# A change to a kernel

A Trainium2 kernel in Tile for eight cores. Each change is traced through the code before it is run; then its result is given, and at the end why.

## The inputs

From the reference program:

~~~python
kernel_name = 'mk_adaln_ffn_d1_seqx_r8_f404a4'
~~~

The reference program's inputs, by name, type and shape, before any split over the cores:

~~~text
x: bfloat16 [128, 32, 512]
cond_128: bfloat16 [128, 128]
fside_S_0: bfloat16 [32]
L0_cond_weight: bfloat16 [32, 8, 9]
L0_cond_c_weight: bfloat16 [32, 128]
L0_ffn_w_gate: bfloat16 [1376, 512]
L0_ffn_w_up: bfloat16 [1376, 512]
L0_ffn_w_down: bfloat16 [512, 1376]
~~~

## The kernel

This version passes the check below.

~~~python
import concourse.bass as bass
import concourse.tile as tile
from concourse import mybir
from concourse.libnrt import PhysicalAddress, get_dma_mask_from_physical
from concourse.replica_groups import logical_to_physical_core_id
BF = mybir.dt.bfloat16
F16 = mybir.dt.float16
F32 = mybir.dt.float32
ALU = mybir.AluOpType
ACTF = mybir.ActivationFunctionType
ET = mybir.EngineType
X = mybir.AxisListType.X
MAGIC = 1536.0
NT = 4
PB = 1280
BLOCKED = (1, 2)
H = 512
INTER = 1376
PADI = 1408
CH = 43
CW = 8 * CH
KT = 11
KA = 6
CORES = ("core_a", "core_b", "hbm")
def input_shard_spec():
    return {
        "x": (CORES, None, None),
        "cond_128": (CORES, None),
        "L0_ffn_w_gate": (CORES, None),
        "L0_ffn_w_up": (CORES, None),
        "L0_ffn_w_down": (CORES, None),
    }
WAVES = [(t, lo, lo + 256) for t in range(3) for lo in (0, 256)]
QUADS = [(t, cb, hb) for t in (3,) for cb in range(2) for hb in range(2)]
NW = 2 + 2 * 4 + len(QUADS)
def kernel(tc, ins, outs):
    nc = tc.nc
    x, cond, fside = ins["x"], ins["cond_128"], ins["fside_S_0"]
    cw, ccw = ins["L0_cond_weight"], ins["L0_cond_c_weight"]
    wg, wu, wd = ins["L0_ffn_w_gate"], ins["L0_ffn_w_up"], ins["L0_ffn_w_down"]
    V, S, P, T = nc.vector, nc.scalar, nc.gpsimd, nc.tensor
    ov = outs[0][:, :, :].rearrange("(r t j) c l -> t (j c) r l", r=8, t=NT)
    with (
        tc.sbuf_pool(name="sb", bufs=1) as sb,
        tc.sbuf_pool(name="work", bufs=2) as wk,
        tc.psum_pool(name="ps", bufs=2) as ps,
    ):
        wl = [sb.tile([128, 8, 2 * 4 * CH], BF, name=f"wl{c}") for c in range(4)]
        wdl = sb.tile([128, 8, KT * 64], BF, name="wdl")
        rx = [sb.tile([128, 8, hi - lo], BF, name=f"rx{i}") for i, (_, lo, hi) in enumerate(WAVES)]
        rt = [sb.tile([128, 8, 256], BF, name=f"rt{t}{cb}") for t in (3,) for cb in range(2)]
        rq = [rt[cb][64 * hb : 64 * hb + 64] for t, cb, hb in QUADS]
        oq = [sb.tile([128, 128], BF, name=f"oq{t}{cb}{hb}") for t, cb, hb in QUADS]
        with (
            tc.collective(
                replica_groups=[list(range(8))],
                shared_outs=[*[w[:] for w in wl], wdl[:], *[r[:] for r in rx], *[r[:] for r in rt]],
                sems=2 + NW,
            ) as cc,
            tc.manual_schedule(engines={ET.PE, ET.DVE, ET.Activation, ET.SP, ET.Pool}),
        ):
            wraw = sb.tile([86, 4, H], BF, name="wraw")
            x3 = sb.tile([96, 16, 520], BF, name="x3")
            wdraw = sb.tile([64, INTER], BF, name="wdraw")
            xt = sb.tile([128, 3, H], BF, name="xt")
            xg = sb.tile([128, 2, 2, 128], BF, name="xg")
            cwr = sb.tile([32, 8, 9], BF, name="cwr")
            condr = sb.tile([16, 128], BF, name="condr")
            ccr = sb.tile([32, 128], BF, name="ccr")
            biasw = sb.tile([128, 32], BF, name="biasw")
            def load_w(eng, w, a, gu):
                eng.dma_start(wraw[:, 2 * gu + a, :], w[86 * a : 86 * a + 86, :])
            def load_x(eng, t, n0, n1):
                eng.dma_start(
                    x3[32 * t : 32 * t + 32, n0:n1, 4 - t : 516 - t],
                    x[n0:n1, :, :].rearrange("n c l -> c n l"),
                )
            idf = sb.tile([128, 128], F32, name="idf")
            gmask = sb.tile([32, 4], F32, name="gmask")
            dummy = sb.tile([128, 1], F32, name="dummy")
            ones = sb.tile([128, 4], BF, name="ones")
            idb = sb.tile([128, 128], BF, name="idb")
            idh = sb.tile([128, 128], F16, name="idh")
            zer = sb.tile([128, H], BF, name="zer")
            load_w(nc.sync, wg, 0, 0)
            load_w(nc.sync, wu, 0, 1)
            nc.sync.dma_start(cwr[:], cw[:, :, :])
            V.memset(zer[:], 0.0)
            for t in range(3):
                rows = slice(32 * t, 32 * t + 32)
                V.memset(x3[rows, :, 0 : 4 - t], 0.0)
                V.memset(x3[rows, :, 516 - t : 520], 0.0)
            V.memset(dummy[:], 0.0)
            V.memset(biasw[:], 0.0)
            V.memset(ones[:], 1.0)
            load_x(nc.sync, 0, 0, 4)
            load_x(nc.sync, 1, 0, 4)
            load_x(nc.sync, 2, 0, 4)
            for n0, n1 in ((4, 8), (8, 12), (12, 16)):
                for t in range(3):
                    load_x(nc.sync, t, n0, n1)
            S.activation(dummy[:], dummy[:], ACTF.Silu)
            P.memset(gmask[:], 1.0)
            P.memset(idf[:], 0.0)
            P.affine_select(
                out=gmask[:], in_=gmask[:], compare_op=ALU.is_ge, fill=0.0, base=0,
                pattern=[[-8, 4]], channel_multiplier=1,
            )
            P.affine_select(
                out=idf[:], in_=idf[:], compare_op=ALU.not_equal, fill=1.0, base=0,
                pattern=[[-1, 128]], channel_multiplier=1,
            )
            P.affine_select(
                out=gmask[:], in_=gmask[:], compare_op=ALU.is_ge, fill=0.0, base=7,
                pattern=[[8, 4]], channel_multiplier=-1,
            )
            nc.gpsimd.dma_start(condr[:], cond[:, :])
            nc.gpsimd.dma_start(ccr[:], ccw[:, :])
            nc.gpsimd.dma_start(biasw[0:1, :], fside[:].rearrange("(a c) -> a c", a=1))
            V.tensor_copy(idb[:], idf[:])
            V.tensor_copy(idh[:], idf[:])
            wam = sb.tile([86, 2, 2], F32, name="wam")
            wsc = sb.tile([86, 2, 2], F32, name="wsc")
            winv = sb.tile([86, 2, 2], F32, name="winv")
            wq16 = sb.tile([86, 4, H], F16, name="wq16")
            wq = sb.tile([86, 4, H], BF, name="wq")
            mine = sb.tile([128, 4, 2, 4, CH], BF, name="mine")
            def w_max(p, gu, eng=V):
                eng.tensor_reduce(
                    wam[:, p, gu : gu + 1], wraw[:, 2 * gu + p, :], axis=X, op=ALU.max, apply_absolute_value=True
                )
            def w_scale(p):
                V.tensor_scalar(wsc[:, p, :], wam[:, p, :], 1.0 / 127.0, 1e-8, op0=ALU.mult, op1=ALU.max)
                V.reciprocal(winv[:, p, :], wsc[:, p, :])
            def w_round(p, gu, eng):
                a = 2 * gu + p
                if eng is S:
                    S.activation(wq16[:, a, :], wraw[:, a, :], ACTF.Copy, bias=MAGIC, scale=winv[:, p, gu : gu + 1])
                else:
                    eng.tensor_scalar(
                        wq16[:, a, :], wraw[:, a, :], winv[:, p, gu : gu + 1], MAGIC, op0=ALU.mult, op1=ALU.add
                    )
            def w_dequant(p, gu, eng):
                a = 2 * gu + p
                eng.tensor_scalar(
                    wq[:, a, :], wq16[:, a, :], -MAGIC, wsc[:, p, gu : gu + 1], op0=ALU.add, op1=ALU.mult
                )
            pws = {}
            def w_transpose(p, gu):
                a = 2 * gu + p
                pw = ps.tile([128, 4, 86], BF, tag="tp", name="pw")
                for k in range(4):
                    T.transpose(pw[:, k, :], wq[:, a, 128 * k : 128 * k + 128], idb[0:86, 0:86])
                pws[p, gu] = pw
            def w_evac(p, gu, hf, copy):
                copy(mine[:, 2 * p + hf, gu, :, :], pws[p, gu][:, :, CH * hf : CH * hf + CH])
            def w_evac2(p, gu, copy):
                src = pws[p, gu][:].rearrange("p k (hf j) -> p hf k j", hf=2)
                copy(mine[:, 2 * p : 2 * p + 2, gu, :, :], src)
            def w_send(*cs):
                for c in cs:
                    cc.remote_dma_broadcast_einops(
                        wl[c][:], mine[:, c].rearrange("p g k j -> p (g k j)"),
                        remote_sem=cc.sems[c], local_sem=cc.sems[6], repeat="R p f -> S p R f",
                    )
                    cc.wait_inc(cc.sems[c], 16, acquire=[wl[c][:]])
            def w_send0(gu):
                cols = slice(4 * CH * gu, 4 * CH * gu + 4 * CH)
                cc.remote_dma_broadcast_einops(
                    wl[0][:, :, cols], mine[:, 0, gu].rearrange("p k j -> p (k j)"),
                    remote_sem=cc.sems[7 * gu], local_sem=cc.sems[6], repeat="R p f -> S p R f",
                )
                cc.wait_inc(cc.sems[7 * gu], 16, acquire=[wl[0][:, :, cols]])
            def keep_warm(n):
                warm = ps.tile([128, H], F32, tag="u", name="warm")
                for _ in range(n):
                    T.matmul(warm[:], zer[:, 0:128], zer[:], start=True, stop=True)
            w3 = sb.tile([96, 3, 32], BF, name="w3")
            wexp = sb.tile([32, 9, 4, 8], BF, name="wexp")
            ctT = sb.tile([128, 48], BF, name="ctT")
            ctx = sb.tile([128, NT], F32, name="ctx")
            p3s = []
            def conv_weights():
                V.tensor_tensor(
                    wexp[:],
                    cwr[:].rearrange("o c t -> o t c").unsqueeze(2).broadcast_to([32, 9, 4, 8]),
                    gmask[:].unsqueeze(1).unsqueeze(3).broadcast_to([32, 9, 4, 8]),
                    op=ALU.mult,
                )
                p3 = ps.tile([96, 3, 32], BF, tag="dn", name="p3")
                for m in range(3):
                    T.transpose(
                        p3[:, m, :], wexp[:, 3 * m : 3 * m + 3].rearrange("o t g c -> o (t g c)"), idb[0:32, 0:32]
                    )
                S.copy(w3[:], p3[:])
            pcs = []
            def context_t():
                pc = ps.tile([128, 48], BF, tag="tp", name="pc")
                T.transpose(pc[:, 0:16], condr[:], idb[0:16, 0:16])
                T.transpose(pc[:, 16:48], ccr[:], idb[0:32, 0:32])
                pcs.append(pc)
            def context_evac():
                S.copy(ctT[:], pcs[0][:])
            def context():
                pctx = ps.tile([128, NT], F32, tag="u", name="pctx")
                cview = ctT[:, 0:16].rearrange("d (t j) -> d j t", j=4)
                for j in range(4):
                    T.matmul(pctx[32 * j : 32 * j + 32, :], ctT[:, 16:48], cview[:, j, :], start=True, stop=False)
                    T.matmul(pctx[32 * j : 32 * j + 32, :], biasw[:], ones[:], start=False, stop=True)
                S.copy(ctx[:], pctx[:])
            xam = sb.tile([128, NT], F32, name="xam")
            sx = sb.tile([128, NT], F32, name="sx")
            epsx = sb.tile([128, NT], F32, name="epsx")
            xinv = sb.tile([128, NT], F32, name="xinv")
            xqT = [sb.tile([128, 4, 128], BF, name=f"xqT{t}") for t in range(NT)]
            xq = [sb.tile([128, H], F16, name=f"xq{t}") for t in range(NT)]
            xc = [sb.tile([128, H], F32, name=f"xc{t}") for t in range(NT)]
            pcvs, pxs = {}, {}
            def conv(t, lo=0, hi=3):
                if lo == 0:
                    pcvs[t] = ps.tile([128, H], F32, tag=("dn", "dn", "g", "dn")[t], name="pcv")
                pcv = pcvs[t]
                for m in range(lo, hi):
                    for j in range(4):
                        T.matmul(
                            pcv[32 * j : 32 * j + 32, :], w3[:, m, :], x3[:, 4 * t + j, 3 * m : 3 * m + 512],
                            start=(m == 0), stop=(m == 2),
                        )
            def x_bias(t):
                S.activation(xc[t][:], pcvs[t][:], ACTF.Identity, bias=ctx[:, t : t + 1])
            def x_max(t):
                V.tensor_reduce(xam[:, t : t + 1], xc[t][:], axis=X, op=ALU.max, apply_absolute_value=True)
            def x_scale(t):
                c1 = slice(t, t + 1)
                V.tensor_scalar(sx[:, c1], xam[:, c1], 1.0 / 127.0, 1e-8, op0=ALU.mult, op1=ALU.max)
            def x_recip(t):
                V.reciprocal(xinv[:, t : t + 1], sx[:, t : t + 1])
            def x_round(t, eng):
                eng.tensor_scalar(xq[t][:], xc[t][:], xinv[:, t : t + 1], MAGIC, op0=ALU.mult, op1=ALU.add)
            def x_round_half(t, i):
                c = slice(256 * i, 256 * i + 256)
                V.tensor_scalar(xq[t][:, c], xc[t][:, c], xinv[:, t : t + 1], MAGIC, op0=ALU.mult, op1=ALU.add)
            def x_transpose_half(t, i):
                px = ps.tile([128, 2, 128], F16, tag="tp", name="pxh")
                for k in range(2):
                    T.transpose(px[:, k, :], xq[t][:, 128 * (2 * i + k) : 128 * (2 * i + k) + 128], idh[:])
                S.activation(xqT[t][:, 2 * i : 2 * i + 2], px[:], ACTF.Copy, bias=-MAGIC)
            def x_transpose(t):
                px = ps.tile([128, 4, 128], F16, tag="tp", name="px")
                for k in range(4):
                    T.transpose(px[:, k, :], xq[t][:, 128 * k : 128 * k + 128], idh[:])
                pxs[t] = px
            def x_evac(t):
                S.activation(xqT[t][:, 0:2], pxs[t][:, 0:2], ACTF.Copy, bias=-MAGIC)
                S.activation(xqT[t][:, 2:4], pxs[t][:, 2:4], ACTF.Copy, bias=-MAGIC)
            dam = sb.tile([64, 1], F32, name="dam")
            dsc = sb.tile([64, 1], F32, name="dsc")
            dinv = sb.tile([64, 1], F32, name="dinv")
            dq16 = sb.tile([64, INTER], F16, name="dq16")
            dq = sb.tile([64, PADI], BF, name="dq")
            dmine = sb.tile([128, KT, 64], BF, name="dmine")
            dam4 = sb.tile([64, 4], F32, name="dam4")
            def d_max4(i):
                V.tensor_reduce(
                    dam4[:, i : i + 1], wdraw[:, CW * i : CW * i + CW], axis=X, op=ALU.max, apply_absolute_value=True
                )
            def d_max():
                V.tensor_reduce(dam[:], dam4[:], axis=X, op=ALU.max)
            def d_scale():
                V.tensor_scalar(dsc[:], dam[:], 1.0 / 127.0, 1e-8, op0=ALU.mult, op1=ALU.max)
                V.reciprocal(dinv[:], dsc[:])
            def d_quant():
                P.tensor_scalar(dq16[:], wdraw[:], dinv[:], MAGIC, op0=ALU.mult, op1=ALU.add)
                P.tensor_scalar(
                    dq[:, 0:INTER].rearrange("p (c r j) -> p c r j", c=4, r=8),
                    dq16[:].rearrange("p (r c j) -> p c r j", c=4, r=8),
                    -MAGIC, dsc[:], op0=ALU.add, op1=ALU.mult,
                )
            def d_send():
                pd = ps.tile([128, KT, 64], BF, tag="dn", name="pd")
                for k in range(KT):
                    T.transpose(pd[:, k, :], kcols(dq, k), idb[0:64, 0:64])
                S.copy(dmine[:], pd[:])
                cc.remote_dma_broadcast_einops(
                    wdl[:], dmine[:].rearrange("p k o -> p (k o)"), remote_sem=cc.sems[4], local_sem=cc.sems[6], repeat="R p f -> S p R f"
                )
                cc.wait_inc(cc.sems[4], 16, acquire=[wdl[:]])
            h = [sb.tile([128, PADI], F32, name=f"h{t}") for t in range(NT)]
            ham = sb.tile([128, NT, 4], F32, name="ham")
            pus, sgs = {}, {}
            def gu_g(c, t):
                wv = wl[c][:].rearrange("p r (g k j) -> p g k r j", g=2, k=4)
                pg = ps.tile([128, CW], F32, tag="g", name="pg")
                for k in range(4):
                    T.matmul(pg[:], xqT[t][:, k, :], wv[:, 0, k], start=(k == 0), stop=(k == 3))
                sg = wk.tile([128, CW], F32, name="sg")
                sgs[c, t] = (pg, sg)
            def gu_silu(c, t):
                pg, sg = sgs[c, t]
                S.activation(sg[:], pg[:], ACTF.Silu, scale=sx[:, t : t + 1])
            def gu_u(c, t, inside=None):
                wv = wl[c][:].rearrange("p r (g k j) -> p g k r j", g=2, k=4)
                pu = ps.tile([128, CW], F32, tag="u", name="pu")
                for k in range(4):
                    if k == 1 and inside:
                        inside()
                    T.matmul(pu[:], xqT[t][:, k, :], wv[:, 1, k], start=(k == 0), stop=(k == 3))
                pus[c, t] = pu
            def gu_mm(c, t):
                gu_g(c, t)
                gu_silu(c, t)
                gu_u(c, t)
            def gu_mul(c, t):
                V.tensor_tensor(h[t][:, CW * c : CW * c + CW], pus[c, t][:], sgs[c, t][1][:], op=ALU.mult)
            def gu_max(c, t):
                V.tensor_reduce(
                    ham[:, t, c : c + 1], h[t][:, CW * c : CW * c + CW], axis=X, op=ALU.max, apply_absolute_value=True
                )
            def gu(c, t):
                gu_mm(c, t)
                gu_mul(c, t)
                gu_max(c, t)
            hscq = sb.tile([128, 2], F32, name="hscq")
            def spread(t):
                for hb in range(2):
                    rows = slice(64 * hb, 64 * hb + 64)
                    for g in range(2):
                        P.tensor_tensor(
                            hscq[64 * g : 64 * g + 64, hb : hb + 1], hs[rows, t : t + 1], sx[rows, t : t + 1],
                            op=ALU.mult,
                        )
            hm = sb.tile([128, NT], F32, name="hm")
            hpre = sb.tile([128, NT], F32, name="hpre")
            hs = sb.tile([128, NT], F32, name="hs")
            hsc = sb.tile([128, NT], F32, name="hsc")
            hinv = sb.tile([128, NT], F32, name="hinv")
            hq = [wk.tile([128, PADI], F16, name="hq") for t in range(NT)]
            hT = {t: sb.tile([128, KT, 128], BF, name=f"hT{t}") for t in (0, 3)}
            hi = [wk.tile([128, PADI], BF, name="hi") for _ in BLOCKED]
            tb = [wk.tile([128, 4, 32, 12], BF, name="tb") for _ in BLOCKED]
            hD = {t: sb.tile([128, 4, 32, 12], BF, name=f"hD{t}") for t in BLOCKED}
            def kcols(ap, k):
                if k == KT - 1:
                    return ap[:, PB:PADI]
                lo = 256 * (k // 2) + k % 2
                return ap[:, lo : lo + 255 : 2]
            def lhs(t, k, b0=0, b1=4):
                if t not in BLOCKED:
                    return hT[t][:, k, 32 * b0 : 32 * b1]
                return hD[t][:].rearrange("p b j k -> p k (b j)")[:, k, 32 * b0 : 32 * b1]
            def h_sub(t):
                n = BLOCKED.index(t)
                V.tensor_scalar(hi[n][:], hq[t][:], MAGIC, 127.0, op0=ALU.subtract, op1=ALU.min)
            def h_blocks(t):
                n = BLOCKED.index(t)
                pairs = tb[n][:].bitcast(F32).rearrange("p q j m -> p m q j")
                V.transpose(pairs[:, 0:5], hi[n][:, 0:PB].bitcast(F32).rearrange("p (m q j) -> p m q j", m=5, q=4))
                V.transpose(tb[n][:, :, :, 10], hi[n][:, PB:PADI].rearrange("p (q j) -> p q j", q=4))
            def h_spread(t, copy, lo, hi):
                n = BLOCKED.index(t)
                for i in range(lo, hi):
                    b, q = i // 4, i % 4
                    to = hD[t][32 * q : 32 * q + 32, b].rearrange("i j k -> i (j k)")
                    frm = tb[n][32 * b : 32 * b + 32, q].rearrange("i j k -> i (j k)")
                    copy(to.bitcast(F32), frm.bitcast(F32))
            def h_pre(t):
                c1 = slice(t, t + 1)
                V.tensor_reduce(hm[:, c1], ham[:, t, 0:3], axis=X, op=ALU.max)
                V.tensor_scalar(hpre[:, c1], hm[:, c1], 1.0 / 127.0, epsx[:, c1], op0=ALU.mult, op1=ALU.max)
            def h_scale(t):
                c1 = slice(t, t + 1)
                V.tensor_scalar(hs[:, c1], ham[:, t, 3:4], 1.0 / 127.0, hpre[:, c1], op0=ALU.mult, op1=ALU.max)
                if t == NT - 1:
                    spread(t)
                V.reciprocal(hinv[:, c1], hs[:, c1])
            Q1, Q2 = 768, PADI
            def h_round(t):
                c1 = slice(t, t + 1)
                if t < NT - 1:
                    V.tensor_tensor(hsc[:, c1], hs[:, c1], sx[:, c1], op=ALU.mult)
                if t == 1:
                    half = PADI // 2
                    S.activation(hq[t][:, half:], h[t][:, half:], ACTF.Copy, bias=MAGIC, scale=hinv[:, c1])
                    P.tensor_scalar(hq[t][:, 0:half], h[t][:, 0:half], hinv[:, c1], MAGIC, op0=ALU.mult, op1=ALU.add)
                    return
                if t < NT - 1:
                    S.activation(hq[t][:, Q1:Q2], h[t][:, Q1:Q2], ACTF.Copy, bias=MAGIC, scale=hinv[:, c1])
                    V.tensor_scalar(hq[t][:, 0:Q1], h[t][:, 0:Q1], hinv[:, c1], MAGIC, op0=ALU.mult, op1=ALU.add)
                    return
                S.activation(hq[t][:, Q1:Q2], h[t][:, Q1:Q2], ACTF.Copy, bias=MAGIC, scale=hinv[:, c1])
                for a, b in ((0, 256), (256, Q1)):
                    V.tensor_scalar(hq[t][:, a:b], h[t][:, a:b], hinv[:, c1], MAGIC, op0=ALU.mult, op1=ALU.add)
            pts = {}
            def h_transpose(t):
                tags = ("tp", "tp")
                for i, (lo, hi) in enumerate(((0, KA), (KA, KT))):
                    pt = ps.tile([128, KA, 128], F16, tag=tags[i], name="pt")
                    for k in range(lo, hi):
                        T.transpose(pt[:, k - lo, :], kcols(hq[t], k), idh[:])
                    pts[t, i] = pt
            def h_evac_a(t):
                V.tensor_scalar(hT[t][:, 0:KA, :], pts[t, 0][:], MAGIC, 127.0, op0=ALU.subtract, op1=ALU.min)
            def h_evac_b(t):
                S.activation(hT[t][:, KA:KT, :], pts[t, 1][:, 0 : KT - KA, :], ACTF.Copy, bias=-MAGIC)
            PIECES = ((0, 1), (1, 3), (3, 6), (6, 9), (9, 11))
            def h_transpose_last(t):
                for i, (lo, hi) in enumerate(PIECES):
                    pt = ps.tile([128, hi - lo, 128], F16, tag=("tp", "tp", "u", "u", "g")[i], name="ptl")
                    for k in range(lo, hi):
                        T.transpose(pt[:, k - lo, :], kcols(hq[t], k), idh[:])
                    pts[t, i] = pt
            def h_evac_last(t):
                for i, (lo, hi) in enumerate(PIECES):
                    if i in (1, 2, 4):
                        V.tensor_scalar(hT[t][:, lo:hi, :], pts[t, i][:], MAGIC, 127.0, op0=ALU.subtract, op1=ALU.min)
                    else:
                        S.activation(hT[t][:, lo:hi, :], pts[t, i][:], ACTF.Copy, bias=-MAGIC)
            dv = wdl[:].rearrange("p r (k o) -> p k r o", k=KT)
            dns = {}
            def down_mm(w, lo, hi):
                t, base, end = WAVES[w]
                if lo == base:
                    dns[w] = ps.tile([128, end - base], F32, tag="dn", name="dn")
                for k in range(KT):
                    T.matmul(
                        dns[w][:, lo - base : hi - base], lhs(t, k), dv[:, k, lo // 64 : hi // 64, :],
                        start=(k == 0), stop=(k == KT - 1),
                    )
            def down(w):
                t, lo, hi = WAVES[w]
                down_mm(w, lo, hi)
                down_out(w)
            def down_out(w):
                t, lo, hi = WAVES[w]
                dn = dns[w]
                V.scalar_tensor_tensor(
                    rx[w][:, 0, :], dn[:], hsc[:, t : t + 1], xt[:, t, lo:hi], op0=ALU.mult, op1=ALU.add
                )
            def down_q(i):
                t, cb, hb = QUADS[i]
                dn = ps.tile([128, 128], F32, tag=("dn", "g")[i // 2], name="dnq")
                for k in range(KT):
                    for g in range(2):
                        o = 4 * cb + 2 * g
                        T.matmul(
                            dn[64 * g : 64 * g + 64, :], lhs(t, k, 2 * hb, 2 * hb + 2),
                            dv[:, k, o : o + 2, :], start=(k == 0), stop=(k == KT - 1),
                        )
                V.scalar_tensor_tensor(
                    oq[i][:], dn[:], hscq[:, hb : hb + 1], xg[:, cb, hb, :],
                    op0=ALU.mult, op1=ALU.add,
                )
                wave(
                    [(rq[i][:, :, 128 * g : 128 * g + 128], oq[i][64 * g : 64 * g + 64, :]) for g in range(2)],
                    rq[i], ov[t][64 * hb : 64 * hb + 64, :, 256 * cb : 256 * cb + 256],
                )
            def gather(w):
                t, lo, hi = WAVES[w]
                n = 128 if t == 0 else 64
                for p in range(0, 128, n):
                    land = rx[w][p : p + n, :, :]
                    wave([(land, land[:, 0, :])], land, ov[t][p : p + n, :, lo:hi])
            def wsem(w):
                return cc.sems[(0, 7, 1, 2, 3, 5)[w] if w < 6 else 2 + w]
            pending, sent_parts = [], []
            def wave(parts, land, dest):
                pending.append((len(sent_parts), parts, land, dest))
                sent_parts.append(len(parts))
            def flush():
                sent = cc.sems[6]
                last = pending[-1][0] == NW - 1
                for arm in tc.SwitchCoreId([ET.Pool, ET.SP], n=128):
                    rank = arm.logical % 8
                    base = arm.logical - rank
                    for w, parts, land, dest in pending:
                        sem = wsem(w)
                        if rank == 0:
                            if len(parts) > 1:
                                for to, frm in parts:
                                    P.tensor_copy(to[:, 0, :], frm)
                            total = 0
                            for r in range(1, 8):
                                ph = logical_to_physical_core_id(base + r)
                                total += get_dma_mask_from_physical(ph, int(arm)).bit_count()
                            cc.wait_inc(sem, total * len(parts), acquire=[land[:, 1:8, :]])
                            nc.sync.dma_start(dest, land)
                        else:
                            ph = logical_to_physical_core_id(base)
                            dst = PhysicalAddress.from_phys(ph)
                            mask = get_dma_mask_from_physical(int(arm), ph)
                            for to, frm in parts:
                                cc.remote_dma(
                                    to[:, rank, :], frm, remote_sem=sem, local_sem=sent,
                                    pid=dst.pnc, routing_id=dst.rid, dma_engine_mask=mask,
                                )
                    if rank and last:
                        cc.wait_inc(sent, sum(sent_parts) * mask.bit_count(), block_collective=True)
                pending.clear()
            keep_warm(7)
            w_max(0, 0)
            conv_weights()
            keep_warm(1)
            w_max(0, 1)
            w_scale(0)
            w_round(0, 0, V)
            w_round(0, 1, V)
            w_dequant(0, 0, V)
            w_dequant(0, 1, V)
            conv(0, 0, 1)
            context_t()
            context_evac()
            conv(0, 1, 3)
            context()
            x_bias(0)
            w_transpose(0, 0)
            w_evac(0, 0, 0, V.tensor_copy)
            w_send0(0)
            w_transpose(0, 1)
            w_evac(0, 1, 0, V.tensor_copy)
            w_send0(1)
            V.memset(wraw[:, 1:4:2, 0:2], 0.0)
            load_w(nc.sync, wg, 1, 0)
            load_w(nc.sync, wu, 1, 1)
            conv(1)
            x_max(0)
            w_evac(0, 0, 1, V.tensor_copy)
            x_bias(1)
            x_scale(0)
            w_evac(0, 1, 1, V.tensor_copy)
            w_send(1)
            nc.gpsimd.dma_start(wdraw[:], wd[:, :])
            conv(2)
            x_bias(2)
            x_recip(0)
            x_round(0, V)
            V.memset(xt[:, :, 0:2], 0.0)
            nc.sync.dma_start(xt[:], x[0:12, :, :].rearrange("(t j) c l -> (j c) t l", t=3))
            conv(3, 0, 2)
            x_max(1)
            x_transpose_half(0, 0)
            x_transpose_half(0, 1)
            conv(3, 2, 3)
            x_bias(3)
            x_scale(1)
            x_recip(1)
            x_round(1, V)
            x_max(2)
            x_scale(2)
            x_recip(2)
            gu_g(0, 0)
            x_max(3)
            x_round(2, P)
            x_scale(3)
            x_recip(3)
            x_round(3, P)
            x_transpose(1)
            x_evac(1)
            gu_silu(0, 0)
            gu_u(0, 0)
            w_max(1, 0)
            gu_mul(0, 0)
            w_max(1, 1)
            gu_g(0, 1)
            x_transpose(2)
            x_evac(2)
            gu_silu(0, 1)
            gu_u(0, 1)
            gu_max(0, 0)
            w_scale(1)
            gu_mul(0, 1)
            d_max4(0)
            w_round(1, 0, P)
            w_round(1, 1, P)
            w_dequant(1, 0, P)
            w_dequant(1, 1, P)
            V.memset(dq[:, INTER:PADI], 0.0)
            for t in range(NT):
                P.memset(h[t][:, INTER:PADI], 0.0)
            for b in tb:
                P.memset(b[:, :, :, 11:12], 0.0)
            gu_g(0, 2)
            x_transpose(3)
            x_evac(3)
            gu_silu(0, 2)
            gu_u(0, 2)
            gu_max(0, 1)
            gu_mul(0, 2)
            d_max4(1)
            gu_mm(0, 3)
            gu_max(0, 2)
            gu_mul(0, 3)
            gu_mm(1, 0)
            w_transpose(1, 0)
            w_transpose(1, 1)
            w_evac2(1, 0, V.tensor_copy)
            w_evac2(1, 1, V.tensor_copy)
            w_send(2, 3)
            d_max4(2)
            gu_mul(1, 0)
            gu_max(0, 3)
            d_max4(3)
            gu_mm(1, 1)
            gu_mul(1, 1)
            d_max()
            gu_max(1, 0)
            d_scale()
            d_quant()
            gu_mm(1, 2)
            gu_max(1, 1)
            gu_mul(1, 2)
            V.tensor_scalar(epsx[:], xinv[:], 1e-8, None, op0=ALU.mult)
            gu_mm(1, 3)
            gu_max(1, 2)
            gu_mul(1, 3)
            gu_mm(2, 0)
            gu_max(1, 3)
            gu_mul(2, 0)
            gu_max(2, 0)
            gu_g(3, 0)
            gu_silu(3, 0)
            gu_u(3, 0, inside=d_send)
            h_pre(0)
            gu_mul(3, 0)
            gu_max(3, 0)
            gu_mm(2, 1)
            h_scale(0)
            h_round(0)
            gu_mul(2, 1)
            gu_max(2, 1)
            gu_mm(3, 1)
            h_transpose(0)
            h_evac_a(0)
            h_evac_b(0)
            h_pre(1)
            gu_mul(3, 1)
            gu_max(3, 1)
            h_scale(1)
            for g in range(2):
                for cb in range(2):
                    lo = 256 * cb + 128 * g
                    nc.gpsimd.dma_start(
                        xg[64 * g : 64 * g + 64, cb],
                        x[12:16, :, lo : lo + 128].rearrange("(h j) c l -> (j c) h l", h=2),
                    )
            gu_mm(2, 2)
            h_round(1)
            gu_mul(2, 2)
            gu_max(2, 2)
            gu_mm(3, 2)
            h_sub(1)
            gu_mul(3, 2)
            h_pre(2)
            h_blocks(1)
            h_spread(1, P.tensor_copy, 0, 4)
            h_spread(1, S.copy, 8, 11)
            gu_max(3, 2)
            h_scale(2)
            down(0)
            h_round(2)
            cc.wait_inc(cc.sems[6], 6 * nc.gpsimd.remote_dma_broadcast_local_sem_inc, block_collective=True)
            gather(0)
            flush()
            h_spread(1, P.tensor_copy, 4, 8)
            h_spread(1, S.copy, 11, 16)
            down(1)
            h_sub(2)
            gather(1)
            flush()
            gu_mm(2, 3)
            h_blocks(2)
            h_spread(2, P.tensor_copy, 0, 5)
            gu_mul(2, 3)
            h_spread(2, V.tensor_copy, 13, 16)
            gu_g(3, 3)
            gu_silu(3, 3)
            gu_u(3, 3)
            h_spread(2, S.copy, 5, 13)
            down(2)
            gather(2)
            gu_mul(3, 3)
            gu_max(2, 3)
            down(3)
            gather(3)
            flush()
            h_pre(3)
            gu_max(3, 3)
            h_scale(3)
            down(4)
            gather(4)
            h_round(3)
            down(5)
            gather(5)
            h_transpose_last(3)
            h_evac_last(3)
            for i in range(4):
                down_q(i)
            flush()
~~~

## The check

Each version is built for the chip and then run in the instruction-level simulator with its race detector on. The run must end, and the outputs must be finite and agree with the reference within bounds. A version can fail by a data race, a semaphore race, a deadlock, NaN or inf, wrong values, a read of memory that it has not written, or a refusal by the build. The simulator fills memory that was never written with NaN and refuses most reads of bytes that still belong to an earlier tile. Tile gives a tile its slot at its first write; tiles of one tag take their slots in the order in which the code first writes them, while other ready work may be reordered; a deadlock over slots is found when the kernel is built.

## Change 1, to the kernel above

~~~diff
--- before.py
+++ after.py
@@ -276,11 +276,19 @@
                     dq16[:].rearrange("p (r c j) -> p c r j", c=4, r=8),
                     -MAGIC, dsc[:], op0=ALU.add, op1=ALU.mult,
                 )
+            tbd = sb.tile([64, 4, 32, 12], BF, name="tbd")
+            def d_blocks():
+                pairs = tbd[:].bitcast(F32).rearrange("p q j m -> p m q j")
+                V.transpose(pairs[:, 0:5], dq[:, 0:PB].bitcast(F32).rearrange("p (m q j) -> p m q j", m=5, q=4))
+                V.transpose(tbd[:, :, :, 10], dq[:, PB:PADI].rearrange("p (q j) -> p q j", q=4))
+            def d_spread(copy, lo, hi):
+                for i in range(lo, hi):
+                    b, q = i // 4, i % 4
+                    copy(
+                        dmine[32 * q : 32 * q + 32, :, 32 * b : 32 * b + 32],
+                        tbd[32 * b : 32 * b + 32, q, :, 0:KT].rearrange("i j k -> i k j"),
+                    )
             def d_send():
-                pd = ps.tile([128, KT, 64], BF, tag="dn", name="pd")
-                for k in range(KT):
-                    T.transpose(pd[:, k, :], kcols(dq, k), idb[0:64, 0:64])
-                S.copy(dmine[:], pd[:])
                 cc.remote_dma_broadcast_einops(
                     wdl[:], dmine[:].rearrange("p k o -> p (k o)"), remote_sem=cc.sems[4], local_sem=cc.sems[6], repeat="R p f -> S p R f"
                 )
@@ -597,28 +605,33 @@
             w_send(2, 3)
             d_max4(2)
             gu_mul(1, 0)
-            gu_max(0, 3)
             d_max4(3)
+            d_max()
+            d_scale()
+            d_quant()
             gu_mm(1, 1)
             gu_mul(1, 1)
-            d_max()
+            gu_max(0, 3)
             gu_max(1, 0)
-            d_scale()
-            d_quant()
             gu_mm(1, 2)
+            gu_mul(1, 2)
             gu_max(1, 1)
-            gu_mul(1, 2)
             V.tensor_scalar(epsx[:], xinv[:], 1e-8, None, op0=ALU.mult)
             gu_mm(1, 3)
+            gu_mul(1, 3)
+            d_blocks()
+            gu_g(2, 0)
+            gu_silu(2, 0)
+            d_spread(P.tensor_copy, 0, 3)
+            d_spread(S.copy, 3, 6)
+            d_spread(V.tensor_copy, 6, 8)
+            d_send()
+            gu_u(2, 0)
             gu_max(1, 2)
-            gu_mul(1, 3)
-            gu_mm(2, 0)
-            gu_max(1, 3)
             gu_mul(2, 0)
             gu_max(2, 0)
-            gu_g(3, 0)
-            gu_silu(3, 0)
-            gu_u(3, 0, inside=d_send)
+            gu_mm(3, 0)
+            gu_max(1, 3)
             h_pre(0)
             gu_mul(3, 0)
             gu_max(3, 0)
~~~

### Trace

1. The diff, hunk by hunk.
 - Hunk 1 adds `tbd` ([64,4,32,12] BF), `d_blocks` (two VectorE transposes of `dq` into `tbd`) and `d_spread` (block copies into `dmine`). It drops from `d_send` the PSUM tile `pd` (tag "dn"), 11 PE transposes and `S.copy(dmine)`.
 - Hunk 2 moves `d_max`, `d_scale` and `d_quant` ahead of `gu_mm(1, 1)` and reorders several `gu_max`/`gu_mul`. `d_send` moves from inside `gu_u(3, 0)` to between `gu_silu(2, 0)` and `gu_u(2, 0)`. The semaphores touched are `sems[4]` and `sems[6]`.

2. Space. `tbd` costs 4·32·12·2 = 3072 B per partition. The large tiles are: `wl` 22016, `wdl` 11264, `rx` 24576, `rt` 8192, `x3` 16640, `h` 22528, `xc` 8192, and about 20160 in the work pool. With the rest the sum is near 190 KB, against about 208 KiB usable (212992 B). It fits.

3. Does the transpose give the layout the broadcast expects? The old form was dmine[p, k, o] = dq[o, kcols(k)[p]], where `lo = 256 * (k // 2) + k % 2` with step 2. As fp32, `dq[:, 0:PB]` holds 640 words, split m=5, q=4, j=32. Word (m,q,j) holds bf16 columns 256m+64q+2j and the next one. After the 32×32 block transpose, tbd[32b+i, q, j, 2m+s] = dq[32b+j, 256m+2(32q+i)+s]. That is kcols(2m+s) at p = 32q+i. For k=10, `dq[:, PB:PADI]` gives column 1280+32q+i. Both agree with the old form.

4. `d_spread` by hand.
 - i=0: b=0, q=0, dmine[0:32, :, 0:32] from tbd[0:32, 0].
 - i=3: b=0, q=3, dmine[96:128, :, 0:32] from tbd[0:32, 3].
 - i=7: b=1, q=3, dmine[96:128, :, 32:64] from tbd[32:64, 3].
 The ranges 0–3, 3–6 and 6–8 cover all eight blocks once. Source and destination are both [32, 11, 32] after `i k j`. Every byte of `dmine` is written.

5. Is any unwritten byte read? Column 11 of `tbd` is never written, and no memset covers it. The read is `0:KT`, columns 0 to 10; fp32 pairs m=0..4 write 0–9 and the bf16 transpose writes 10. The pad `dq[:, INTER:PADI]` is zeroed by `V.memset(dq[:, INTER:PADI], 0.0)` earlier. No NaN arises here.

6. Operand legality. All the new copies go from SBUF to SBUF, starting at partitions 0, 32, 64 or 96, with partitions in dim 0 only. GpSimd touches no PSUM. Each copy has one tensor input, so the quadrant hang with two SBUF inputs does not apply.

7. Quantization order. `d_max4(0)` to `d_max4(2)` are already emitted, and `d_max4(3)` now stands directly before `d_max()`; `d_scale` and `d_quant` follow. `dam4` is whole when it is read.

8. Are the maxima kept? Columns (0,3), (1,0), (1,1), (1,2), (1,3) and (2,0) are each still present once. `h_pre(0)` reads `ham[:, 0, 0:3]`, and `gu_max(0,0)`, `(1,0)` and `(2,0)` all precede it. `epsx` also precedes it.

9. Could slots deadlock? Tag "dn" loses `pd`, so `down(0)` simply follows the conv tiles. Writing sg(2,0) needs sg(1,2) released by `gu_mul(1, 2)`, which VectorE issues before `d_blocks`. pg(2,0) needs pg(1,2), released by its silu. pu(2,0) needs pu(1,2), released by the same multiply. `d_blocks` waits only on `d_quant` and earlier VectorE work. No cycle forms.

10. The removed block also carried an ordering. Before, the broadcast of `dmine` depended on PE transposes issued inside `gu_u(3, 0)`, after `gu_g(3, 0)` and the first `gu_u(3, 0)` matmul. The Trainium skill's TensorE page states that matmuls start and complete in program order. PE had by then read `wl[0]` to `wl[3]`, so the waits on `sems[0]`, `[7]`, `[1]`, `[2]` and `[3]` that acquire them had been met before this core's `wdl` broadcast left.

11. Does anything need that order? `wsem` reuses semaphores: `(0, 7, 1, 2, 3, 5)[w]`. Wave 4, the first half of `gather(3)`, increments rank 0's `sems[3]` from ranks 1 to 7. On rank 0 the same semaphore counts the `wl[3]` broadcast: `cc.wait_inc(cc.sems[c], 16, acquire=[wl[c][:]])` with c=3. For the reuse to be ordered, a sender must know that rank 0 has passed that wait, or that the increments which the wait counts have landed. A sender reaches wave 4 only after `down` reads `wdl`, which needs rank 0's `d_send`. That broadcast is the link from rank 0 back to the senders.

12. What precedes rank 0's `d_send` now? `dmine` is written by Pool, ScalarE and VectorE copies.
 - The ScalarE copies follow `gu_silu(2, 0)`, which needs `gu_g(2, 0)`, so `wl[2]` and `sems[2]` are covered.
 - The VectorE work follows `gu_mul(1, 3)`, which covers `wl[0]` and `wl[1]`, hence `sems[0]`, `[7]` and `[1]`.
 - The first reader of `wl[3]` is `gu_g(3, 0)`, in `gu_mm(3, 0)`, issued after `d_send` and `gu_u(2, 0)`. Nothing that `dmine` depends on reads `wl[3]`.

13. Does another line close `sems[3]`? The wait on `sems[6]` for 6 increments counts this core's own sends: two `w_send0`, `w_send(1)`, `w_send(2, 3)` and `d_send` make 6, unchanged. It tells a sender about its own outgoing data, not about rank 0's wait. A sender's own `wl[3]` shows that rank 0 sent, not that rank 0 received all eight shares.

14. One escape remains. If `cc.wait_inc` holds the Pool queue at its place in `w_send(2, 3)`, Pool would pass the `sems[3]` wait before issuing `d_send`, and the order would survive. Which engine carries a plain `wait_inc` is not shown. The printed calls lean the other way: plain waits name an `acquire` range, as if tied to its reader, and only the special ones carry `block_collective=True`.

15. If the wait sits with the reader, rank 0 may still be waiting for `sems[3]` ≥ 16 from late `wl[3]` shares while a fast rank's wave 4 increments arrive. Different increments could then meet one wait. In practice the distance is long, but no dependency enforces it.

16. Weighing. Layout, coverage, memory and slots hold. The riskiest change is the earlier `d_send`, which no longer follows the first use of `wl[3]`, while `sems[3]` is reused by wave 4. The forecast is a semaphore race on `sems[3]`; a pass remains possible if plain waits sit on the Pool queue.

Verdict before the run: it fails with a semaphore race (chance of passing: 41 in 100).

### Result

The version failed with a semaphore race.

~~~text
concourse.bass_interp.WorkerRaceCondition: Worker process crashed during simulation: 1 (exit code 1)
Worker 1 raised bass_rust.SemaphoreRace: core 3 (I-1133) increments semaphore 104:collective_3_88 from 16 to 32 and is ordered neither after PE (I-4021)'s wait for it >= 16 nor after core 5 (I-499) (incremented it to 2), core 7 (I-499) (incremented it to 4), core 1 (I-499) (incremented it to 6), core 0 (I-499) (incremented it to 8), core 6 (I-499) (incremented it to 10), core 4 (I-499) (incremented it to 12), core 3 (I-499) (incremented it to 14), core 2 (I-499) (incremented it to 16), which that wait counted: on hardware it may land first and be what that wait saw instead.
~~~

## Trying a fix

Steps 11, 12 and 15 found it. PE (I-4021) waits for sems[3] >= 16, the eight I-499 shares of 2 filling wl[3]; core 3's I-1133, 16 to 32, is likely wave 4. Rank 0's wdl broadcast must again depend on its first wl[3] read.

~~~diff
--- before.py
+++ after.py
@@ -624,4 +624,6 @@
             gu_silu(2, 0)
             d_spread(P.tensor_copy, 0, 3)
+            gu_g(3, 0)
+            gu_silu(3, 0)
             d_spread(S.copy, 3, 6)
             d_spread(V.tensor_copy, 6, 8)
@@ -631,5 +633,5 @@
             gu_mul(2, 0)
             gu_max(2, 0)
-            gu_mm(3, 0)
+            gu_u(3, 0)
             gu_max(1, 3)
             h_pre(0)
~~~

The ScalarE copies into dmine now follow gu_silu(3, 0), which waits for gu_g(3, 0) on PE and so for sems[3]. The broadcast reads dmine, and senders need it before wave 4, so their increments come after the wait. The pg and sg tiles of (2, 0) and (3, 0) fill both slots of their tags; the older ones are released by silu and gu_mul(1, 3) beforehand. Space is unchanged. A fault that the race hid remains the main risk. Chance of passing: 88 in 100.

The patched version passed the check.

The pass confirms that the order through `gu_g(3, 0)` is enough for the detector; the patched version was not run on a chip. That I-1133 is wave 4, which the try called likely, follows from the code: besides the `wl[3]` broadcast, wave 4 is the only user of `sems[3]`, and all eight shares of that broadcast are I-499. The patch cures the fault and keeps `dmine` free of PE transposes. It gives up part of the early send, which waits for `wl[3]` again. Giving wave 4 a slot of its own in `wsem`, with `sems` one larger, would remove the reuse instead.

## Why change 1 failed

The rule that decides, from the message, is that an increment on a reused semaphore must be ordered after the earlier wait, or after the increments that the wait counted. A plain `wait_inc` holds no engine, so rank 0 waits for `wl[3]` at its first reader. Before the change, the PE transposes inside `gu_u(3, 0)` came after that reader and fed `dmine`. With the change, nothing that `dmine` depends on follows that reader, so the `wdl` broadcast no longer orders wave 4 after the wait, and nothing orders wave 4 after all eight `wl[3]` shares either.

On a chip the early count would have to overtake late `wl[3]` shares, which nothing printed shows.

The trace in hindsight. Steps 11 and 12 decided it, and both hold. The recount agrees: 6 local sends, 14 waves, 8 spread blocks, 3072 B for `tbd`, and a total near 190 KB. Step 14 was left open on which engine carries a plain `wait_inc`: it executes nothing and holds no engine, and the message puts the wait on PE, so that escape closes and step 15's case holds. Step 12's cover of `sems[0]`, `[7]`, `[1]` and `[2]` agrees with the patched version, which still reuses those four and passed.

To carry over. When a change moves a broadcast earlier or takes its PE work away, list each semaphore slot reused later and check that the increment that reuses it is still ordered after the receiver's earlier wait on that slot, or after the increments which that wait counted.
